# A change to a kernel

A Trainium2 kernel in raw Bass. Each change is traced through the code before it is run; then its result is given, and at the end why.

## The inputs

From the reference program:

~~~python
kernel_name = 'mk_vit_tower_d1_tok_img512_r4_0f24f9'
~~~

The reference program's inputs, by name, type and shape:

~~~text
x: float32 [64, 3, 196, 196]
L0_tok_W: float32 [128, 588]
L0_tok_b: float32 [128]
L0_tok_token: float32 [1, 128]
L0_tok_pos: float32 [197, 128]
L0_attn_Wk: float32 [128, 128]
L0_attn_bk: float32 [128]
L0_attn_Wv: float32 [128, 128]
L0_attn_bv: float32 [128]
L0_attn_Wq: float32 [128, 128]
L0_attn_bq: float32 [128]
L0_attn_Wo: float32 [128, 128]
L0_attn_bo: float32 [128]
L0_ffn_r_w1: float32 [128, 32]
L0_ffn_r_b1: float32 [32]
L0_ffn_r_w2: float32 [32, 3]
L0_ffn_r_b2: float32 [3]
L0_ffn_wq0: float32 [128, 128]
L0_ffn_wk0: float32 [128, 128]
L0_ffn_wv0: float32 [128, 128]
L0_ffn_wo0: float32 [128, 128]
L0_ffn_wq1: float32 [128, 128]
L0_ffn_wk1: float32 [128, 64]
L0_ffn_wv1: float32 [128, 64]
L0_ffn_wo1: float32 [128, 128]
L0_ffn_wq2: float32 [128, 128]
L0_ffn_wk2: float32 [128, 16]
L0_ffn_wv2: float32 [128, 16]
L0_ffn_wo2: float32 [128, 128]
~~~

## The kernel

This version passes the check below. Parts that the changes do not touch are left out, as marked.

~~~python
from contextlib import ExitStack
import concourse.bass as bass
from concourse import mybir
B, C, H, P, D = 64, 3, 196, 14, 128
N = H // P
S = N * N + 1
T = (S + 1) // 2
SP = 2 * T
IN = C * P * P
HEADS, DK = 8, 16
KV = (8, 4, 1)
ROWS = C * P
SHIFTS = 3
STEPS = (P + SHIFTS - 1) // SHIFTS
KROWS = SHIFTS * ROWS
LR, DECAY, EPS = 0.1, 0.9, 1e-05
RING = 16
PEEL = 32
BATCH = 4
SPLIT = 4
BIAS_ROW = SPLIT * DK + 2
CHUNK = 2 * SP
# ... lines 23 to 25 left out
ALU = mybir.AluOpType
ACT = mybir.ActivationFunctionType
AX = mybir.AxisListType
class Image:
    def __init__(self, round_, ring):
        self.round, self.ring = round_, ring
    @property
    def i(self):
        return self.round * RING + self.ring
    def back(self, lag):
        return Image(self.round + (self.ring - lag) // RING, (self.ring - lag) % RING)
    def exists(self):
        return not isinstance(self.round, int) or 0 <= self.i < B
    def has(self, earlier):
        return not isinstance(self.round, int) or self.i >= earlier
    def use(self, places):
        return self.round * (RING // places) + self.ring // places + 1
def run_slots(engine, slot, lag):
    for n in range(PEEL):
        slot(Image(n // RING, n % RING))
    with engine.Fori(PEEL // RING, B // RING) as turn:
        for u in range(RING):
            slot(Image(turn, u))
    for n in range(B, B + lag):
        slot(Image(n // RING, n % RING))
def two(ap):
    return ap.rearrange("p (t e) -> p t e", t=2)
def column(of):
    return of.rearrange("(d a) -> d a", a=1)
def keys(kt):
    return T if kt == 0 else S - T
SHIFTED, PATCHED, TURNED, ADDED, ROUTED = 2, 3, 4, 5, 9
PROJECTED, STACKED, MAXED, TOPPED, MIXING, ENDING, STORED = 10, 11, 12, 13, 14, 15, 16
IMGS, TURNS = 4, 8
def tower(nc, ins, out):
    with ExitStack() as ctx:
        sb = lambda name, shape, dt=F32: ctx.enter_context(nc.sbuf_tensor(name, shape, dt))
        sem = lambda name: ctx.enter_context(nc.semaphore(name))
        image = ins["x"]
        ident = sb("ident", [128, 128])
        w_rows, w_perm = sb("w_rows", [128, IN]), sb("w_perm", [128, STEPS, 128])
# ... lines 67 to 78 left out
        eps, ones = sb("eps", [T, 2]), sb("ones", [T, 2])
        r_w1, r_b1 = sb("r_w1", [D, D // 4]), sb("r_b1", [D // 4, 1])
        r_w1_mean, r_w2, r_b2 = sb("r_w1_mean", [D, D // 4]), sb("r_w2", [D // 4, len(KV)]), sb("r_b2", [1, len(KV)])
        raw = [[sb(f"raw{i}{k}", [D, D if k in "qo" else n * DK]) for k in ("qk" if n == HEADS else "qkv")]
               for i, n in enumerate(KV)]
        sets = sb("sets", [D, len(KV) * 4 * D])
        img = [sb(f"img{j}", [KROWS, N * H]) for j in range(IMGS)]
        cols = [sb(f"cols{j}", [KROWS, STEPS, SP]) for j in range(2)]
# ... lines 87 to 98 left out
        sums = sb("sums", [D, TURNS])
        hidden, logits = sb("hidden", [D // 4, BATCH]), sb("logits", [1, BATCH, len(KV)])
        best, total, rtotal = (sb(x, [1, BATCH]) for x in ("best", "total", "rtotal"))
        less, e = sb("less", [1, BATCH, len(KV)]), sb("e", [1, BATCH, len(KV)])
        chance = sb("chance", [1, BATCH, len(KV)])
        best12, not0, is2, is2_1, chosen = (sb(x, [1, BATCH]) for x in ("best12", "not0", "is2", "is2_1", "chosen"))
        choice = sb("choice", [1, RING], I32)
# ... lines 106 to 108 left out
        qk = [sb(f"qk{j}", [D, 4, SP], F32R) for j in range(2)]
        stack = [sb(f"stack{j}", [BIAS_ROW + 2, HEADS, 2, SP], F32R) for j in range(4)]
        v_ones = [sb(f"v_ones{j}", [T, 2, HEADS, 2 * DK]) for j in range(2)]
        top = sb("top", [T, 2, HEADS])
        top_halves = sb("top_halves", [T, 2, 128])
        top_rows = [sb(f"top_rows{j}", [2 * HEADS, SP], F32R) for j in range(2)]
        prob = sb("prob", [T, 8, CHUNK])
        mix = sb("mix", [D, 2, SP])
# ... lines 117 to 119 left out
        ps = ctx.enter_context(nc.psum_tensor("ps", [128, 8, 512], F32))
        M0, E0, MIX, CX, CY, CZ = 0, 2, 4, 5, 6, 7
        w_rows_in, tok_in, attn_in, ffn_in = sem("w_rows_in"), sem("tok_in"), sem("attn_in"), sem("ffn_in")
        pool_step, dve_step, pe_step, dve_inner = sem("pool_step"), sem("dve_step"), sem("pe_step"), sem("dve_inner")
        w_tok_ready, add_ready, mask_ready, w_kq_ready, w_vo_ready = (
            sem(x) for x in ("w_tok_ready", "add_ready", "mask_ready", "w_kq_ready", "w_vo_ready"))
        img_padded, pads_ready, x_pads_ready, half_ready, cols_padded = (
            sem(x) for x in ("img_padded", "pads_ready", "x_pads_ready", "half_ready", "cols_padded"))
# ... lines 128 to 131 left out
        cols_ready, patches_done, h0_ready, stats1_done, mv1_done = (
            sem(x) for x in ("cols_ready", "patches_done", "h0_ready", "stats1_done", "mv1_done"))
        var1_done, rstd1_done, scaled1_done, shift1_done, norm1_done, kept = (
            sem(x) for x in ("var1_done", "rstd1_done", "scaled1_done", "shift1_done", "norm1_done", "kept"))
        turned1, x1t_ready, z_done, z_ready, scores_done, att_ready = (
            sem(x) for x in ("turned1", "x1t_ready", "z_done", "z_ready", "scores_done", "att_ready"))
# ... lines 138 to 155 left out
        IMG_DMAS, SHIFT_DMAS, STACK_DMAS = 16 * C, 16 * (SHIFTS - 1), 16 * SPLIT
        block = ctx.enter_context(nc.Block())
        def batch_of(b):
            return b.round * (RING // BATCH) + b.ring // BATCH + 1
        @block.sync
        def _(sp):
            sp.dma_start(w_rows[:, :], ins["L0_tok_W"]).then_inc(w_rows_in, 16)
            sp.wait_ge(img_padded, IMGS)
            def shift(b):
                place = img[b.ring % IMGS]
                sp.wait_ge(img_in[b.ring % IMGS], IMG_DMAS * b.use(IMGS))
                for g in range(1, SHIFTS):
                    width = N * H - g * STEPS
                    sp.dma_start(place[g::SHIFTS, 0:width],
                                 place[0::SHIFTS, g * STEPS:N * H]).then_inc(img_shifted[b.ring % IMGS], 16)
            def stack_up(b):
                sp.wait_ge(lo_ready, b.i + 1)
                if b.has(4):
                    sp.wait_ge(e_done, 8 * b.i - 24)
                if b.ring < 4 and not b.has(4):
                    sp.wait_ge(stack_set, 4)
                for s, (q_half, k_half) in enumerate(((0, 2), (0, 3), (1, 2), (1, 3))):
                    sp.dma_start(stack[b.ring % 4][s:SPLIT * DK:SPLIT, :, :, :].bitcast(F32),
                                 qk[b.ring % 2][:, q_half:k_half + 1:k_half - q_half, :].bitcast(F32)
                                 ).then_inc(stacked[b.ring % 4], 16)
            def store(b):
                sp.wait_ge(h2_ready, b.i + 1)
                for t in range(2):
                    sp.dma_start(out[bass.ds(b.i, 1), t * T:t * T + keys(t), :].rearrange("a s e -> (a s) e"),
                                 h1[b.ring][0:keys(t), t, :]).then_inc(stored[b.ring], 16)
            def bias_rows(b):
                sp.wait_ge(top_ready, b.i + 1)
                sp.dma_start(stack[b.ring % 4][BIAS_ROW:BIAS_ROW + 2, :, 0, :].bitcast(F32),
                             top_rows[b.ring % 2][:, :].bitcast(F32)).then_inc(top_in[b.ring % 4], 16)
            def load(b):
                if b.has(IMGS):
                    sp.wait_ge(cols_ready, b.i - IMGS + 1)
                for c in range(C):
                    src = image[bass.ds(b.i, 1), c, :, :].rearrange("a (i p) w -> (a p) i w", p=P)
                    r0 = SHIFTS * P * c
                    sp.dma_start(img[b.ring % IMGS][r0:r0 + SHIFTS * P:SHIFTS, 0:N * H].rearrange("p (i w) -> p i w", w=H),
                                 src).then_inc(img_in[b.ring % IMGS], 16)
            def slot(n):
                plan = [(shift, n.back(SHIFTED)), (stack_up, n.back(STACKED)), (store, n.back(STORED)),
                        (bias_rows, n.back(TOPPED)), (load, n)]
                for step, b in plan:
                    if b.exists():
                        step(b)
            run_slots(sp, slot, STORED)
            for j in range(RING):
                sp.wait_ge(stored[j], 32 * B // RING)
        @block.gpsimd
        def _(pool):
            nc.gpsimd.memset(ident[:, :], 0.0).then_inc(pool_step, 1)
            nc.gpsimd.iota(steps_i[:, 0:2], pattern=[[T, 2]], base=0, channel_multiplier=1).then_inc(pool_step, 1)
            nc.gpsimd.iota(steps_i[:, 2:3], pattern=[[0, 1]], base=-1, channel_multiplier=-1).then_inc(pool_step, 1)
            nc.gpsimd.memset(decay[:, :], DECAY).then_inc(pool_step, 1)
            nc.gpsimd.memset(causal[:, :], LR).then_inc(pool_step, 1)
            nc.gpsimd.memset(eps[:, :], EPS)
            nc.gpsimd.memset(ones[:, :], 1.0)
            nc.gpsimd.memset(half[:, :], -0.5).then_inc(half_ready, 1)
            pool.wait_ge(pool_step, 5)
            nc.gpsimd.affine_select(out=ident[:, :], in_=ident[:, :], compare_op=ALU.not_equal, fill=1.0, base=0,
                                    pattern=[[-1, 128]], channel_multiplier=1).then_inc(pool_step, 1)
            nc.gpsimd.tensor_copy(steps_f[:, :], steps_i[:, :]).then_inc(pool_step, 1)
            nc.gpsimd.affine_select(out=causal[:, :], in_=causal[:, :], compare_op=ALU.is_ge, fill=0.0,
                                    base=-1, pattern=[[1, SP]], channel_multiplier=-1).then_inc(pool_step, 1)
            pool.wait_ge(pool_step, 8)
            nc.gpsimd.tensor_tensor(powers[:, :], decay[:, :], steps_f[:, :], ALU.pow).then_inc(pool_step, 1)
            pool.wait_ge(half_ready, 1)
            def set_stack_rows():
                pool.wait_ge(kept, 1)
                for j in range(4):
                    nc.gpsimd.memset(stack[j][SPLIT * DK:, :, 0, :].bitcast(F32), 0.0)
                    nc.gpsimd.memset(stack[j][SPLIT * DK:, :, 1, :].bitcast(F32), 1.0).then_inc(stack_set, 1)
                pool.wait_ge(stack_set, 4)
            def build_sets():
                pool.wait_ge(ffn_in, 16 * 16)
                for i, n in enumerate(KV):
                    rep = HEADS // n
                    set_of = sets[:, i * 4 * D:(i + 1) * 4 * D].rearrange("p (w e) -> p w e", w=4)
                    nc.gpsimd.tensor_copy(set_of[:, 0, :].rearrange("p (d h) -> p d h", d=DK),
                                          raw[i][0][:, :].rearrange("p (h d) -> p d h", d=DK))
                    for g in range(rep):
                        last = nc.gpsimd.tensor_copy(
                            set_of[:, 1, :].rearrange("p (d r g) -> p d r g", d=DK, g=rep)[:, :, :, g],
                            raw[i][1][:, :].rearrange("p (r d) -> p d r", d=DK))
                        if n == HEADS:
                            continue
                        last = nc.gpsimd.tensor_copy(
                            set_of[:, 2, :].rearrange("p (r g d) -> p r g d", d=DK, g=rep)[:, :, g, :],
                            raw[i][2][:, :].rearrange("p (r d) -> p r d", d=DK))
                last.then_inc(sets_built, 1)
                pool.wait_ge(sets_built, 1)
            def weights_of(b):
                which = pool.value_load(choice[0:1, b.ring:b.ring + 1], min_val=0, max_val=len(KV) - 1)
                return pool.snap(which * 4 * D)
            def copy_qk(b):
                if b.ring % BATCH == 0:
                    pool.wait_ge(chosen_ready, batch_of(b))
                    nc.gpsimd.tensor_tensor(chosen[:, :], is2_1[:, :], not0[:, :], ALU.mult).then_inc(product_ready, 1)
                    pool.wait_ge(half_ready, 1)
                    pool.wait_ge(product_ready, batch_of(b))
                    nc.gpsimd.tensor_copy(choice[:, b.ring:b.ring + BATCH], chosen[:, :]).then_inc(choice_ready, 1)
                    pool.wait_ge(half_ready, 1)
                    pool.wait_ge(choice_ready, batch_of(b))
                first_column = weights_of(b)
                if b.has(2):
                    pool.wait_ge(qk_done, b.i - 1)
                nc.gpsimd.tensor_copy(w_in[b.ring % 2][:, :, :].rearrange("p w e -> p (w e)"),
                                      sets[:, bass.ds(first_column, 2 * D)]).then_inc(w_copied, 1)
            def copy_v(b):
                first_column = weights_of(b)
                if b.has(2):
                    pool.wait_ge(v_done, b.i - 1)
                if b.has(4):
                    pool.wait_ge(fin_done, b.i - 3)
                nc.gpsimd.tensor_copy(wv_in[b.ring % 2][:, :],
                                      sets[:, bass.ds(first_column + 2 * D, D)]).then_inc(wv_copied, 1)
                nc.gpsimd.tensor_copy(wo_in[b.ring % 4][:, :],
                                      sets[:, bass.ds(first_column + 3 * D, D)]).then_inc(wo_copied, 1)
            def spread2(b):
                pool.wait_ge(mv2_done, b.i + 1)
                nc.gpsimd.tensor_tensor(var2[:, :], mv2[:, :, 1], eps[:, :], ALU.add).then_inc(var2_done, 1)
                pool.wait_ge(var2_done, b.i + 1)
                if b.has(1):
                    pool.wait_ge(norm2_done, b.i)
                nc.gpsimd.tensor_tensor(rstd2[:, :], var2[:, :], half[:, :], ALU.pow).then_inc(rstd2_done, 1)
            def normalise1(b):
                pool.wait_ge(mv1_done, b.i + 1)
                if b.has(2):
                    pool.wait_ge(u_done, b.i - 1)
                nc.gpsimd.tensor_tensor(var1[:, :], mv1[:, :, 1], eps[:, :], ALU.add).then_inc(var1_done, 1)
                pool.wait_ge(var1_done, b.i + 1)
                nc.gpsimd.tensor_tensor(rstd1[:, :], var1[:, :], half[:, :], ALU.pow).then_inc(rstd1_done, 1)
                pool.wait_ge(rstd1_done, b.i + 1)
                nc.gpsimd.tensor_tensor(scaled1[:, :], mv1[:, :, 0], rstd1[:, :], ALU.mult).then_inc(scaled1_done, 1)
                pool.wait_ge(scaled1_done, b.i + 1)
                nc.gpsimd.tensor_tensor(shift1[:, :], ones[:, :], scaled1[:, :], ALU.subtract).then_inc(shift1_done, 1)
                pool.wait_ge(half_ready, 1)
                pool.wait_ge(shift1_done, b.i + 1)
                for t in range(2):
                    last = nc.gpsimd.tensor_scalar(xhat1[b.ring % 2][:, t, :], h0[:, t * D:(t + 1) * D],
                                                   rstd1[:, t:t + 1], shift1[:, t:t + 1], ALU.mult, ALU.add)
                last.then_inc(norm1_done, 1)
            def keep_h0(b):
                pool.wait_ge(attn_in, 16 * 9)
                pool.wait_ge(h0_ready, b.i + 1)
                if b.has(RING):
                    pool.wait_ge(stored[b.ring], 32 * b.round)
                nc.gpsimd.tensor_tensor(h1[b.ring][:, :, :], two(h0[:, :]), bo_rows[:, :, :], ALU.add).then_inc(kept, 1)
            def slot(n):
                plan = [(copy_qk, n.back(PROJECTED)), (copy_v, n.back(TOPPED)), (spread2, n.back(ADDED)),
                        (normalise1, n.back(PATCHED)), (keep_h0, n.back(PATCHED))]
                for step, b in plan:
                    if b.exists():
                        step(b)
                if isinstance(n.round, int) and n.i == PATCHED:
                    set_stack_rows()
                if isinstance(n.round, int) and n.i == TURNED:
                    build_sets()
            run_slots(pool, slot, TOPPED)
        @block.tensor
        def _(pe):
            pe.wait_ge(pool_step, 6)
            pe.wait_ge(dve_step, 1)
            for s in range(STEPS):
                last = nc.tensor.transpose(ps[:, s, 0:D], w_perm[:, s, :], ident[:, :])
            last.then_inc(pe_step, 1)
            pe.wait_ge(attn_in, 16 * 9)
            for k in range(3):
                last = nc.tensor.transpose(ps[:, CX, k * D:(k + 1) * D], w_raw[k][:, :], ident[:, :])
            last.then_inc(pe_step, 1)
            pe.wait_ge(dve_step, 2)
            for t in range(2):
                last = nc.tensor.matmul(ps[0:T, CY, t * T:(t + 1) * T], power_wide[:, t, :], ident[0:T, 0:T],
                                        start=True, stop=True)
            last.then_inc(pe_step, 1)
            pe.wait_ge(dve_step, 3)
            nc.tensor.matmul(ps[:, CZ, 0:D], w_bias[1][:, :], w_bias[0][:, :], start=True, stop=True)
            nc.tensor.matmul(ps[:, CZ, D:2 * D], w_bias[2][:, :], wo_attn[:, :], start=True, stop=True).then_inc(pe_step, 1)
            pe.wait_ge(pads_ready, 1)
            pe.wait_ge(w_tok_ready, 1)
            pe.wait_ge(w_vo_ready, 1)
            def patches(b, t):
                if t == 0:
                    pe.wait_ge(cols_ready, b.i + 1)
                    if b.has(1):
                        pe.wait_ge(h0_ready, b.i)
                    last_qk = b.back(PROJECTED + 1 - PATCHED)
                    if last_qk.exists():
                        pe.wait_ge(lo_ready, last_qk.i + 1)
                for s in range(STEPS):
                    last = nc.tensor.matmul(ps[0:T, CX, t * D:(t + 1) * D],
                                            cols[b.ring % 2][:, s, t * T:(t + 1) * T], w_tok[0:KROWS, s, :],
                                            start=(s == 0), stop=(s == STEPS - 1))
                if t == 1:
                    last.then_inc(patches_done, 1)
            def turn_normed1(b):
                pe.wait_ge(norm1_done, b.i + 1)
                if b.has(1):
                    pe.wait_ge(u_ready, b.i)
                for t in range(2):
                    last = nc.tensor.transpose(ps[:, CY, t * T:(t + 1) * T], xhat1[b.ring % 2][:, t, :], ident[0:T, 0:T])
                last.then_inc(turned1, 1)
            def project_z(b):
                pe.wait_ge(x1t_ready, b.i + 1)
                topped = b.back(TOPPED - TURNED)
                if topped.exists():
                    pe.wait_ge(top_ready, topped.i + 1)
                nc.tensor.matmul(ps[:, CY, 0:SP], w_kq[:, :], x1t[:, :], start=True, stop=True).then_inc(z_done, 1)
            def scores(b):
                pe.wait_ge(z_ready, b.i + 1)
                routing = b.back(ROUTED - TURNED)
                if routing.ring % BATCH == 0 and routing.exists():
                    pe.wait_ge(hid_ready, batch_of(routing))
                nc.tensor.matmul(ps[0:T, CY, 0:SP], zt[:, 0:T], x1t[:, :], start=True, stop=True)
                nc.tensor.matmul(ps[0:T, CY, SP:SP + T], zt[:, T:SP], x1t[:, T:SP],
                                 start=True, stop=True).then_inc(scores_done, 1)
            def weigh(b):
                pe.wait_ge(att_ready, b.i + 1)
                xhat = xhat1[b.ring % 2]
                nc.tensor.matmul(ps[:, CY, 0:T], xhat[:, 0, :], att[:, 0:T], start=True, stop=True)
                nc.tensor.matmul(ps[:, CY, T:SP], xhat[:, 0, :], att[:, T:SP], start=True, stop=False)
                nc.tensor.matmul(ps[:, CY, T:SP], xhat[:, 1, :], att[:, SP:SP + T],
                                 start=False, stop=True).then_inc(u_done, 1)
            def attend_out(b):
                pe.wait_ge(u_ready, b.i + 1)
                ended = b.back(ENDING + 1 - ADDED)
                if ended.exists():
                    pe.wait_ge(h2_ready, ended.i + 1)
                elif b.has(1):
                    pe.wait_ge(x2t_ready, b.i)
                for t in range(2):
                    last = nc.tensor.matmul(ps[0:T, CZ, t * D:(t + 1) * D], ut[:, t * T:(t + 1) * T], w_vo[:, :],
                                            start=True, stop=True)
                last.then_inc(out_done, 1)
            def turn_normed2(b):
                pe.wait_ge(norm2_done, b.i + 1)
                ended = b.back(ENDING - ADDED)
                if ended.exists():
                    pe.wait_ge(mixed_ready, ended.i + 1)
                for t in range(2):
                    last = nc.tensor.transpose(ps[:, CZ, t * T:(t + 1) * T], xhat2[:, t, :], ident[0:T, 0:T])
                last.then_inc(turned2, 1)
            def route_hidden(b):
                pe.wait_ge(x2t_ready, b.i + BATCH)
                ended = b.back(ENDING - ROUTED)
                if ended.exists():
                    pe.wait_ge(mix_ready, ended.i + 1)
                if not b.has(BATCH):
                    pe.wait_ge(w1_ready, 1)
                    pe.wait_ge(ffn_in, 16 * 16)
                nc.tensor.matmul(ps[0:D // 4, MIX, 400:400 + BATCH], r_w1_mean[:, :], sums[:, b.ring % TURNS:b.ring % TURNS + BATCH],
                                 start=True, stop=True).then_inc(hid_done, 1)
            def route_logits(b):
                turned = b.back(TURNED - ROUTED)
                if not turned.exists():
                    pe.wait_ge(hid_ready, batch_of(b))
                for j in range(BATCH):
                    at = 400 + j * len(KV)
                    last = nc.tensor.matmul(ps[0:1, MIX, at:at + len(KV)], hidden[:, j:j + 1], r_w2[:, :],
                                            start=True, stop=True)
                last.then_inc(log_done, 1)
            def project_qk(b):
                pe.wait_ge(w_copied, b.i + 1)
                topped = b.back(TOPPED - PROJECTED)
                if topped.exists():
                    pe.wait_ge(v_ready, topped.i + 1)
                else:
                    pe.wait_ge(h0_ready, b.i + 1 + PROJECTED - PATCHED)
                    if b.has(1):
                        pe.wait_ge(lo_ready, b.i)
                nc.tensor.matmul(ps[:, CX, 0:SP], w_in[b.ring % 2][:, 0, :], x2t[b.ring % TURNS][:, :], start=True, stop=True)
                nc.tensor.matmul(ps[:, CX, SP:2 * SP], w_in[b.ring % 2][:, 1, :], x2t[b.ring % TURNS][:, :],
                                 start=True, stop=True).then_inc(qk_done, 1)
            def project_v(b):
                pe.wait_ge(wv_copied, b.i + 1)
                patched = b.back(PATCHED - TOPPED)
                last_qk = b.back(PROJECTED + 1 - TOPPED)
                if patched.exists():
                    pe.wait_ge(h0_ready, patched.i + 1)
                elif last_qk.exists():
                    pe.wait_ge(lo_ready, last_qk.i + 1)
                else:
                    pe.wait_ge(v_ready, b.i)
                for t in range(2):
# ... lines 443 to 445 left out
            def max_scores(b, c):
                if c == 0:
                    pe.wait_ge(stacked[b.ring % 4], STACK_DMAS * b.use(4))
                if b.has(1) or c >= 2:
                    pe.wait_ge(m_read, 8 * b.i + c - 1)
                qt = c // 4
                for j in range(2):
                    h = 2 * (c % 4) + j
                    last = nc.tensor.matmul(ps[0:T, M0 + c % 2, j * SP:(j + 1) * SP],
                                            stack[b.ring % 4][0:BIAS_ROW, h, 0, qt * T:(qt + 1) * T],
                                            stack[b.ring % 4][0:BIAS_ROW, h, 1, :], start=True, stop=True)
                last.then_inc(m_done, 1)
            def turn_top(b):
                pe.wait_ge(split_done, b.i + 1)
                if b.has(1):
                    pe.wait_ge(top_ready, b.i)
                added = b.back(ADDED - TOPPED)
                if added.exists():
                    pe.wait_ge(u_ready, added.i + 1)
                for t in range(2):
                    last = nc.tensor.transpose(ps[:, CY, SP + t * T:SP + (t + 1) * T], top_halves[:, t, :], ident[0:T, 0:T])
                last.then_inc(top_turned, 1)
            def key_scores(b, c):
                if c == 0:
                    pe.wait_ge(top_in[b.ring % 4], 16 * b.use(4))
                if b.has(1) or c >= 2:
                    pe.wait_ge(exp_done, 8 * b.i + c - 1)
                kt = (c // 2) % 2
                for j in range(2):
                    h = 4 * (c // 4) + 2 * (c % 2) + j
                    last = nc.tensor.matmul(ps[0:T, E0 + c % 2, j * SP:(j + 1) * SP],
                                            stack[b.ring % 4][:, h, 1, kt * T:(kt + 1) * T],
                                            stack[b.ring % 4][:, h, 0, :], start=True, stop=True)
                last.then_inc(e_done, 1)
            def mix_values(b, g):
                if g == 0:
                    routed = b.back(ROUTED - MIXING)
                    if routed.ring % BATCH == 0 and routed.exists():
                        pe.wait_ge(log_ready, batch_of(routed))
                    pe.wait_ge(v_ready, b.i + 1)
# ... lines 486 to 496 left out
            def row_mix(b):
                pe.wait_ge(mix_ready, b.i + 1)
                added = b.back(ADDED - ENDING)
                if added.exists():
                    pe.wait_ge(h1_ready, added.i + 1)
                elif b.has(1):
                    pe.wait_ge(h2_ready, b.i)
                for t in range(2):
                    for g in range(2):
                        at = (2 * t + g) * D
                        last = nc.tensor.transpose(ps[0:T, CZ, at:at + D], mix[:, g, t * T:(t + 1) * T], ident[:, :])
                last.then_inc(mix_rowed, 1)
            def turn_mixed(b):
                pe.wait_ge(mixed_ready, b.i + 1)
                for t in range(2):
                    last = nc.tensor.transpose(ps[:, CZ, SP + t * T:SP + (t + 1) * T], mixed[:, t, :], ident[0:T, 0:T])
                last.then_inc(mixed_turned, 1)
            def project_out(b):
                pe.wait_ge(mixed_t_ready, b.i + 1)
                pe.wait_ge(wo_copied, b.i + 1)
                added = b.back(ADDED - ENDING)
                if added.exists():
                    pe.wait_ge(x2t_ready, added.i + 1)
                for t in range(2):
                    last = nc.tensor.matmul(ps[0:T, CZ, t * D:(t + 1) * D], mixed_t[:, t * T:(t + 1) * T],
                                            wo_in[b.ring % 4][:, :], start=True, stop=True)
                last.then_inc(fin_done, 1)
            def slot(n):
                patched, turned, added = n.back(PATCHED), n.back(TURNED), n.back(ADDED)
                projected, maxed, topped = n.back(PROJECTED), n.back(MAXED), n.back(TOPPED)
                mixing, ending = n.back(MIXING), n.back(ENDING)
                routing = n.back(ROUTED) if n.back(ROUTED).ring % BATCH == 0 else Image(-1, 0)
                plan = [
                    (max_scores, maxed, 0), (key_scores, mixing, 0), (max_scores, maxed, 1), (key_scores, mixing, 1),
                    (attend_out, added), (turn_top, topped), (turn_normed1, turned), (patches, patched, 0),
                    (mix_values, ending, 1),
                    (max_scores, maxed, 2), (key_scores, mixing, 2), (max_scores, maxed, 3), (key_scores, mixing, 3),
                    (patches, patched, 1), (project_z, turned), (row_mix, ending), (route_hidden, routing),
                    (max_scores, maxed, 4), (key_scores, mixing, 4), (max_scores, maxed, 5), (key_scores, mixing, 5),
                    (scores, turned), (route_logits, routing), (project_v, topped), (turn_normed2, added),
                    (turn_mixed, ending), (mix_values, mixing, 0),
                    (max_scores, maxed, 6), (key_scores, mixing, 6), (max_scores, maxed, 7), (key_scores, mixing, 7),
                    (project_qk, projected), (weigh, turned), (project_out, ending),
                ]
                for step, b, *which in plan:
                    if b.exists():
                        step(b, *which)
            run_slots(pe, slot, ENDING)
        @block.vector
        def _(dve):
# ... lines 547 to 559 left out
            last.then_inc(dve_step, 1)
            dve.wait_ge(pool_step, 9)
            nc.vector.tensor_copy(power_wide[:, :, :], powers[:, 0:2].unsqueeze(2).to_broadcast([T, 2, T])).then_inc(dve_step, 1)
            nc.vector.memset(x1t[:, S:SP], 0.0)
# ... lines 564 to 580 left out
            dve.wait_ge(dve_inner, 3)
            for k in range(3):
                last = nc.vector.tensor_scalar(w_shift[:, k:k + 1], w_shift[:, k:k + 1], b_raw[k][:, :], 1.0 / D,
                                               ALU.subtract, ALU.mult)
            last.then_inc(dve_inner, 1)
            dve.wait_ge(dve_inner, 4)
            for k in range(3):
                last = nc.vector.tensor_scalar(w_bias[k][:, :], ps[:, CX, k * D:(k + 1) * D], w_shift[:, k:k + 1], None,
                                               ALU.subtract)
            last.then_inc(dve_step, 1)
            dve.wait_ge(pe_step, 3)
            nc.vector.scalar_tensor_tensor(mask[:, 0:SP], ps[0:T, CY, 0:SP], powers[:, 2:3], causal[:, :], ALU.mult, ALU.mult)
            nc.vector.scalar_tensor_tensor(mask[:, SP:SP + T], ps[0:T, CY, 0:T], powers[:, 2:3], causal[:, 0:T],
                                           ALU.mult, ALU.mult).then_inc(mask_ready, 1)
            dve.wait_ge(mask_ready, 1)
            dve.wait_ge(add_ready, 1)
            dve.wait_ge(x_pads_ready, 1)
            dve.wait_ge(halves_set, 1)
            nc.vector.memset(w_shift[:, 0:1], 0.0).then_inc(pads_ready, 1)
            def tokens(b):
                dve.wait_ge(patches_done, b.i + 1)
                if b.has(1):
                    dve.wait_ge(kept, b.i)
                    dve.wait_ge(norm1_done, b.i)
                nc.vector.tensor_tensor(two(h0[:, :]), two(ps[0:T, CX, 0:2 * D]), add_rows[:, :, :],
                                        ALU.add).then_inc(h0_ready, 1)
                dve.wait_ge(h0_ready, b.i + 1)
                for t in range(2):
                    last = nc.vector.bn_stats(stats1[:, t, :], h0[:, t * D:(t + 1) * D])
                last.then_inc(stats1_done, 1)
                dve.wait_ge(add_ready, 1)
                dve.wait_ge(stats1_done, b.i + 1)
                for t in range(2):
                    last = nc.vector.bn_aggr(mv1[:, t, :], stats1[:, t, :])
                last.then_inc(mv1_done, 1)
                if not b.has(1):
                    dve.wait_ge(ffn_in, 16 * 16)
                    nc.vector.tensor_scalar(r_w1_mean[:, :], r_w1[:, :], 1.0 / S, None, ALU.mult).then_inc(w1_ready, 1)
            def mask_scores(b):
                dve.wait_ge(scores_done, b.i + 1)
                if b.has(1):
                    dve.wait_ge(u_done, b.i)
                nc.vector.tensor_tensor(att[:, :], ps[0:T, CY, 0:SP + T], mask[:, :], ALU.mult).then_inc(att_ready, 1)
            def add_attention(b):
                dve.wait_ge(out_done, b.i + 1)
                dve.wait_ge(kept, b.i + 1)
                nc.vector.tensor_tensor(h1[b.ring][:, :, :], two(ps[0:T, CZ, 0:2 * D]), h1[b.ring][:, :, :], ALU.add).then_inc(h1_ready, 1)
                dve.wait_ge(add_ready, 1)
                dve.wait_ge(h1_ready, b.i + 1)
                for t in range(2):
                    last = nc.vector.bn_stats(stats2[:, t, :], h1[b.ring][:, t, :])
                last.then_inc(stats2_done, 1)
                dve.wait_ge(add_ready, 1)
                dve.wait_ge(stats2_done, b.i + 1)
                for t in range(2):
                    last = nc.vector.bn_aggr(mv2[:, t, :], stats2[:, t, :])
                last.then_inc(mv2_done, 1)
            def normalise2(b):
                dve.wait_ge(rstd2_done, b.i + 1)
                if b.has(1):
                    dve.wait_ge(turned2, b.i)
                for t in range(2):
                    last = nc.vector.tensor_scalar(xhat2[:, t, :], h1[b.ring][:, t, :],
                                                   mv2[:, t, 0:1], rstd2[:, t:t + 1], ALU.subtract, ALU.mult)
                last.then_inc(norm2_done, 1)
            def route_relu(b):
                dve.wait_ge(hid_done, batch_of(b))
                if b.has(BATCH):
                    dve.wait_ge(log_done, batch_of(b) - 1)
                nc.vector.tensor_scalar(hidden[:, :], ps[0:D // 4, MIX, 400:400 + BATCH], r_b1[:, :], 0.0,
                                        ALU.add, ALU.max).then_inc(hid_ready, 1)
            def route_bias(b):
                dve.wait_ge(log_done, batch_of(b))
                if b.has(BATCH):
                    dve.wait_ge(chosen_ready, batch_of(b) - 1)
                nc.vector.tensor_tensor(logits[:, :, :], ps[0:1, MIX, 400:400 + BATCH * len(KV)].rearrange("p (j k) -> p j k", j=BATCH),
                                        r_b2[:, :].unsqueeze(1).to_broadcast([1, BATCH, len(KV)]), ALU.add).then_inc(log_ready, 1)
                dve.wait_ge(log_ready, batch_of(b))
                nc.vector.tensor_reduce(best[:, :], logits[:, :, :], AX.X, ALU.max).then_inc(best_ready, 1)
                dve.wait_ge(best_ready, batch_of(b))
                nc.vector.tensor_tensor(less[:, :, :], logits[:, :, :], best[:, :].unsqueeze(2).to_broadcast([1, BATCH, len(KV)]),
                                        ALU.subtract).then_inc(less_done, 1)
            def choose(b):
# ... lines 664 to 668 left out
                dve.wait_ge(route_step, done + 2)
                nc.vector.tensor_tensor(chance[:, :, :], e[:, :, :], rtotal[:, :].unsqueeze(2).to_broadcast([1, BATCH, len(KV)]),
                                        ALU.mult).then_inc(route_step, 1)
                dve.wait_ge(route_step, done + 3)
# ... lines 673 to 680 left out
            def maximum(b, c):
                dve.wait_ge(m_done, 8 * b.i + c + 1)
                if c == 0 and b.has(1):
                    dve.wait_ge(split_done, b.i)
                columns = ps[0:T, M0 + c % 2, 0:CHUNK].rearrange("p (h s) -> p h s", h=2)[:, :, 0:S]
                nc.vector.tensor_reduce(top[:, c // 4, 2 * (c % 4):2 * (c % 4) + 2], columns, AX.X, ALU.max,
                                        negate=True).then_inc(m_read, 1)
            def low_halves(b):
                dve.wait_ge(hi_ready, b.i + 1)
                nc.vector.tensor_tensor(qk[b.ring % 2][:, 1::2, :], two(ps[:, CX, 0:2 * SP]),
                                        qk[b.ring % 2][:, 0::2, :].bitcast(F32), ALU.subtract).then_inc(lo_ready, 1)
            def split_top(b):
                dve.wait_ge(m_read, 8 * b.i + 8)
                if b.has(1):
                    dve.wait_ge(top_turned, b.i)
                nc.vector.tensor_copy(top_halves[:, :, 0:HEADS].bitcast(F32R), top[:, :, :]).then_inc(split_hi, 1)
                dve.wait_ge(split_hi, b.i + 1)
                nc.vector.tensor_tensor(top_halves[:, :, HEADS:2 * HEADS], top[:, :, :], top_halves[:, :, 0:HEADS],
                                        ALU.subtract).then_inc(split_done, 1)
            def normalise(b):
                dve.wait_ge(mix_rowed, b.i + 1)
                view = ps[0:T, CZ, :].rearrange("p (x c) -> p x c", c=2 * DK)
                nc.vector.reciprocal(rsum[:, :], view[:, :, DK]).then_inc(rsum_done, 1)
                dve.wait_ge(rsum_done, b.i + 1)
                if b.has(1):
                    dve.wait_ge(mixed_turned, b.i)
                nc.vector.tensor_tensor(mixed[:, :, :].rearrange("p t (x c) -> p (t x) c", c=DK), view[:, :, 0:DK],
                                        rsum[:, :].unsqueeze(2).to_broadcast([T, 16, DK]),
                                        ALU.mult).then_inc(mixed_ready, 1)
            def finish(b):
                dve.wait_ge(fin_done, b.i + 1)
                nc.vector.tensor_tensor(h1[b.ring][:, :, :], two(ps[0:T, CZ, 0:2 * D]), h1[b.ring][:, :, :], ALU.add).then_inc(h2_ready, 1)
            def slot(n):
                patched, turned, added = n.back(PATCHED), n.back(TURNED), n.back(ADDED)
                projected, maxed, ending = n.back(PROJECTED), n.back(MAXED), n.back(ENDING)
                routing = n.back(ROUTED) if n.back(ROUTED).ring % BATCH == 0 else Image(-1, 0)
                choosing = n.back(ROUTED + 1) if n.back(ROUTED + 1).ring % BATCH == 0 else Image(-1, 0)
                plan = [(choose, choosing), (maximum, maxed, 0), (maximum, maxed, 1), (add_attention, added),
                        (maximum, maxed, 2), (maximum, maxed, 3), (normalise2, added), (tokens, patched),
                        (normalise, ending), (route_relu, routing), (maximum, maxed, 4), (maximum, maxed, 5),
                        (route_bias, routing), (mask_scores, turned), (maximum, maxed, 6), (maximum, maxed, 7),
                        (split_top, maxed), (finish, ending), (low_halves, projected)]
                for step, b, *which in plan:
                    if b.exists():
                        step(b, *which)
            run_slots(dve, slot, ENDING)
        @block.scalar
        def _(act):
            for to, name in ((w_raw[0], "Wq"), (w_raw[1], "Wk"), (w_raw[2], "Wv"), (wo_attn, "Wo")):
                act.dma_start(to[:, :], ins[f"L0_attn_{name}"]).then_inc(attn_in, 16)
            for to, name in zip(b_raw, ("bq", "bk", "bv")):
                act.dma_start(to[:, :], column(ins[f"L0_attn_{name}"])).then_inc(attn_in, 16)
            for t in range(2):
                act.dma_start(bo_rows[:, t, :], ins["L0_attn_bo"].partition_broadcast(T)).then_inc(attn_in, 16)
            act.dma_start(pos_rows[:, 0, :], ins["L0_tok_pos"][0:T, :]).then_inc(tok_in, 16)
            act.dma_start(pos_rows[0:S - T, 1, :], ins["L0_tok_pos"][T:S, :]).then_inc(tok_in, 16)
            act.dma_start(plus_rows[0:1, 0, :], ins["L0_tok_token"]).then_inc(tok_in, 16)
            act.dma_start(plus_rows[1:T, 0, :], ins["L0_tok_b"].partition_broadcast(T - 1)).then_inc(tok_in, 16)
            act.dma_start(plus_rows[0:S - T, 1, :], ins["L0_tok_b"].partition_broadcast(S - T)).then_inc(tok_in, 16)
            act.wait_ge(pe_step, 1)
            nc.scalar.activation(w_tok[:, :, :], ps[:, 0:STEPS, 0:D], ACT.Copy).then_inc(w_tok_ready, 1)
            act.wait_ge(pe_step, 4)
            nc.scalar.activation(w_kq[:, :], ps[:, CZ, 0:D], ACT.Copy)
            nc.scalar.activation(w_vo[:, :], ps[:, CZ, D:2 * D], ACT.Copy).then_inc(w_vo_ready, 1)
            for to, name in ((r_w1, "r_w1"), (r_w2, "r_w2")):
                act.dma_start(to[:, :], ins[f"L0_ffn_{name}"]).then_inc(ffn_in, 16)
            act.dma_start(r_b1[:, :], column(ins["L0_ffn_r_b1"])).then_inc(ffn_in, 16)
            act.dma_start(r_b2[:, :], ins["L0_ffn_r_b2"].rearrange("(a k) -> a k", a=1)).then_inc(ffn_in, 16)
            for i in range(len(KV)):
                set_of = sets[:, i * 4 * D:(i + 1) * 4 * D].rearrange("p (w e) -> p w e", w=4)
                act.dma_start(raw[i][0][:, :], ins[f"L0_ffn_wq{i}"]).then_inc(ffn_in, 16)
                act.dma_start(raw[i][1][:, :], ins[f"L0_ffn_wk{i}"]).then_inc(ffn_in, 16)
                v_to = set_of[:, 2, :] if KV[i] == HEADS else raw[i][2][:, :]
                act.dma_start(v_to, ins[f"L0_ffn_wv{i}"]).then_inc(ffn_in, 16)
                act.dma_start(set_of[:, 3, :], ins[f"L0_ffn_wo{i}"]).then_inc(ffn_in, 16)
            act.wait_ge(x_pads_ready, 1)
            act.wait_ge(cols_padded, 2)
            act.wait_ge(ones_set, 1)
            def patch_columns(b, part):
                if part == 0:
                    act.wait_ge(img_in[b.ring % IMGS], IMG_DMAS * b.use(IMGS))
                    act.wait_ge(img_shifted[b.ring % IMGS], SHIFT_DMAS * b.use(IMGS))
                    if b.has(2):
                        act.wait_ge(patches_done, b.i - 1)
                first, end = ((0, 3), (3, STEPS))[part]
                last = nc.scalar.activation(cols[b.ring % 2][:, first:end, 1:S],
                                            img[b.ring % IMGS][:, :].rearrange("p (t w) -> p w t", w=P)[:, first:end, :],
                                            ACT.Copy)
                if part == 1:
                    last.then_inc(cols_ready, 1)
            def keep_x1t(b):
                act.wait_ge(turned1, b.i + 1)
                if b.has(1):
                    act.wait_ge(scores_done, b.i)
                nc.scalar.activation(x1t[:, 0:S], ps[:, CY, 0:S], ACT.Copy).then_inc(x1t_ready, 1)
            def keep_z(b):
                act.wait_ge(z_done, b.i + 1)
                if b.has(1):
                    act.wait_ge(scores_done, b.i)
                nc.scalar.activation(zt[:, :], ps[:, CY, 0:SP], ACT.Copy).then_inc(z_ready, 1)
            def keep_u(b):
                act.wait_ge(u_done, b.i + 1)
                if b.has(1):
                    act.wait_ge(out_done, b.i)
                nc.scalar.activation(ut[:, :], ps[:, CY, 0:SP], ACT.Copy).then_inc(u_ready, 1)
            def keep_x2t(b):
                act.wait_ge(turned2, b.i + 1)
                if b.has(TURNS):
                    act.wait_ge(v_done, b.i - TURNS + 1)
                nc.scalar.activation(x2t[b.ring % TURNS][:, 0:S], ps[:, CZ, 0:S], ACT.Copy,
                                     accum_out=sums[:, b.ring % TURNS:b.ring % TURNS + 1]).then_inc(x2t_ready, 1)
            def route_exp(b):
                act.wait_ge(less_done, batch_of(b))
                nc.scalar.activation(e[:, :, :], less[:, :, :], ACT.Exp).then_inc(e_ready, 1)
            def high_halves(b):
                act.wait_ge(qk_done, b.i + 1)
                if b.has(2):
                    act.wait_ge(stacked[(b.ring - 2) % 4], STACK_DMAS * b.back(2).use(4))
                nc.scalar.activation(qk[b.ring % 2][:, 0::2, :], two(ps[:, CX, 0:2 * SP]), ACT.Copy).then_inc(hi_ready, 1)
            def exponent(b, c):
                act.wait_ge(e_done, 8 * b.i + c + 1)
                if b.has(1):
                    act.wait_ge(pv_done, 2 * b.i - (1 if c < 4 else 0))
                nc.scalar.activation(prob[:, c, :], ps[0:T, E0 + c % 2, 0:CHUNK], ACT.Exp,
                                     scale=DK ** -0.5).then_inc(exp_done, 1)
            def top_row(b):
                act.wait_ge(top_turned, b.i + 1)
                if b.has(2):
                    act.wait_ge(top_in[(b.ring - 2) % 4], 16 * b.back(2).use(4))
                nc.scalar.activation(top_rows[b.ring % 2][:, :], ps[0:2 * HEADS, CY, SP:2 * SP], ACT.Copy).then_inc(top_ready, 1)
            def keep_v(b):
                act.wait_ge(v_done, b.i + 1)
                if b.has(2):
                    act.wait_ge(pv_done, 2 * (b.i - 1))
                nc.scalar.activation(v_ones[b.ring % 2][:, :, :, 0:DK],
                                     ps[0:T, CX, 0:2 * D].rearrange("p (t h d) -> p t h d", t=2, d=DK),
                                     ACT.Copy).then_inc(v_ready, 1)
            def keep_mix(b):
                act.wait_ge(pv_done, 2 * (b.i + 1))
                if b.has(1):
                    act.wait_ge(mix_rowed, b.i)
                nc.scalar.activation(mix[:, :, :].rearrange("p g s -> p (g s)"), ps[:, MIX, 0:2 * SP],
                                     ACT.Copy).then_inc(mix_ready, 1)
            def keep_mixed_t(b):
                act.wait_ge(mixed_turned, b.i + 1)
                if b.has(1):
                    act.wait_ge(fin_done, b.i)
                nc.scalar.activation(mixed_t[:, :], ps[:, CZ, SP:2 * SP], ACT.Copy).then_inc(mixed_t_ready, 1)
            def slot(n):
                shifted, turned, added = n.back(SHIFTED), n.back(TURNED), n.back(ADDED)
                projected, topped, mixing, ending = n.back(PROJECTED), n.back(TOPPED), n.back(MIXING), n.back(ENDING)
                routing = n.back(ROUTED) if n.back(ROUTED).ring % BATCH == 0 else Image(-1, 0)
                plan = [(exponent, mixing, 0), (exponent, mixing, 1), (keep_x1t, turned), (top_row, topped),
                        (keep_mix, ending),
                        (exponent, mixing, 2), (exponent, mixing, 3), (keep_z, turned), (patch_columns, shifted, 0),
                        (exponent, mixing, 4), (exponent, mixing, 5), (keep_v, topped), (keep_mixed_t, ending),
                        (keep_x2t, added),
                        (exponent, mixing, 6), (exponent, mixing, 7), (route_exp, routing), (high_halves, projected),
                        (keep_u, turned), (patch_columns, shifted, 1)]
                for step, b, *which in plan:
                    if b.exists():
                        step(b, *which)
            run_slots(act, slot, ENDING)
def build(nc, ins, out):
    tower(nc, ins, out)
INPUTS = ["x", "L0_tok_W", "L0_tok_b", "L0_tok_token", "L0_tok_pos",
          "L0_attn_Wk", "L0_attn_bk", "L0_attn_Wv", "L0_attn_bv", "L0_attn_Wq", "L0_attn_bq", "L0_attn_Wo", "L0_attn_bo",
          "L0_ffn_r_w1", "L0_ffn_r_b1", "L0_ffn_r_w2", "L0_ffn_r_b2",
          "L0_ffn_wq0", "L0_ffn_wk0", "L0_ffn_wv0", "L0_ffn_wo0",
          "L0_ffn_wq1", "L0_ffn_wk1", "L0_ffn_wv1", "L0_ffn_wo1",
          "L0_ffn_wq2", "L0_ffn_wk2", "L0_ffn_wv2", "L0_ffn_wo2"]
def kernel(**inputs):
# ... lines 853 to 855 left out
    nc = bacc.Bacc("TRN2", target_bir_lowering=False, num_devices=1)
    arrays, ins = {}, {}
    for name in INPUTS:
        a = np.ascontiguousarray(inputs[name])
        arrays[f"in_{name}"] = a
        ins[name] = nc.dram_tensor(f"in_{name}", a.shape, mybir.dt.from_np(a.dtype), kind="ExternalInput").ap()
    out = nc.dram_tensor("out", (B, S, D), F32, kind="ExternalOutput").ap()
    build(nc, ins, out)
    return run_bass_kernel_spmd(nc, [arrays], core_ids=[0]).results[0]["out"]
~~~

## The check

Each version is built for the chip and then run in the instruction-level simulator with its race detector on. The run must end, and the outputs must be finite and agree with the reference within bounds. A version can fail by a data race, a semaphore race, a deadlock, NaN or inf, wrong values, a read of memory that it has not written, or a refusal by the build. The simulator fills memory that was never written with NaN and refuses most reads of bytes that still belong to an earlier tile. The race detector takes semaphore waits and drains, with what follows from them, as order. Queue order serves between TensorE's matmuls and transposes, except in the row-tile case below; on another engine it does not order a compute instruction's write after an earlier compute instruction's read, whatever the distance. It also counts as data races, when nothing orders them, two engines on one PSUM bank and 32-partition quadrant, reads included; two matmuls from different row tiles of one tiling mode into one bank and quadrant; and two Pool instructions in which different Q7 cores both read or both write the same 16 partitions, the cores being counted from each operand's start partition. A wait on an engine's compute instruction covers its earlier compute instructions. Most reads of SBUF or PSUM bytes last written under another tensor's name are refused, padding included.

## Change 1, to the kernel above

~~~diff
--- before.py
+++ after.py
@@ -195,12 +195,33 @@
                     r0 = SHIFTS * P * c
                     sp.dma_start(img[b.ring % IMGS][r0:r0 + SHIFTS * P:SHIFTS, 0:N * H].rearrange("p (i w) -> p i w", w=H),
                                  src).then_inc(img_in[b.ring % IMGS], 16)
+            def ffn_weights(i):
+                set_of = sets[:, i * 4 * D:(i + 1) * 4 * D].rearrange("p (w e) -> p w e", w=4)
+                sp.dma_start(raw[i][0][:, :], ins[f"L0_ffn_wq{i}"]).then_inc(ffn_in, 16)
+                sp.dma_start(raw[i][1][:, :], ins[f"L0_ffn_wk{i}"]).then_inc(ffn_in, 16)
+                v_to = set_of[:, 2, :] if KV[i] == HEADS else raw[i][2][:, :]
+                sp.dma_start(v_to, ins[f"L0_ffn_wv{i}"]).then_inc(ffn_in, 16)
+                sp.dma_start(set_of[:, 3, :], ins[f"L0_ffn_wo{i}"]).then_inc(ffn_in, 16)
+            def routing_weights():
+                for to, name in ((r_w1, "r_w1"), (r_w2, "r_w2")):
+                    sp.dma_start(to[:, :], ins[f"L0_ffn_{name}"]).then_inc(ffn_in, 16)
+                sp.dma_start(r_b1[:, :], column(ins["L0_ffn_r_b1"])).then_inc(ffn_in, 16)
+                sp.dma_start(r_b2[:, :], ins["L0_ffn_r_b2"].rearrange("(a k) -> a k", a=1)).then_inc(ffn_in, 16)
             def slot(n):
-                plan = [(shift, n.back(SHIFTED)), (stack_up, n.back(STACKED)), (store, n.back(STORED)),
+                shifted = n.back(SHIFTED)
+                if isinstance(n.round, int) and n.i == 1:
+                    shifted = n.back(1)
+                if isinstance(n.round, int) and n.i == SHIFTED:
+                    shifted = Image(-1, 0)
+                plan = [(shift, shifted), (stack_up, n.back(STACKED)), (store, n.back(STORED)),
                         (bias_rows, n.back(TOPPED)), (load, n)]
                 for step, b in plan:
                     if b.exists():
                         step(b)
+                if isinstance(n.round, int) and 3 <= n.i < 3 + len(KV):
+                    ffn_weights(n.i - 3)
+                if isinstance(n.round, int) and n.i == 3 + len(KV):
+                    routing_weights()
             run_slots(sp, slot, STORED)
             for j in range(RING):
                 sp.wait_ge(stored[j], 32 * B // RING)
@@ -224,7 +245,7 @@
             nc.gpsimd.tensor_tensor(powers[:, :], decay[:, :], steps_f[:, :], ALU.pow).then_inc(pool_step, 1)
             pool.wait_ge(half_ready, 1)
             def set_stack_rows():
-                pool.wait_ge(kept, 1)
+                pool.wait_ge(pool_step, 9)
                 for j in range(4):
                     nc.gpsimd.memset(stack[j][SPLIT * DK:, :, 0, :].bitcast(F32), 0.0)
                     nc.gpsimd.memset(stack[j][SPLIT * DK:, :, 1, :].bitcast(F32), 1.0).then_inc(stack_set, 1)
@@ -310,10 +331,9 @@
                 for step, b in plan:
                     if b.exists():
                         step(b)
-                if isinstance(n.round, int) and n.i == PATCHED:
-                    set_stack_rows()
-                if isinstance(n.round, int) and n.i == TURNED:
+                if isinstance(n.round, int) and n.i == ROUTED - 2:
                     build_sets()
+            set_stack_rows()
             run_slots(pool, slot, TOPPED)
         @block.tensor
         def _(pe):
@@ -613,7 +633,7 @@
                 for t in range(2):
                     last = nc.vector.bn_aggr(mv1[:, t, :], stats1[:, t, :])
                 last.then_inc(mv1_done, 1)
-                if not b.has(1):
+                if isinstance(b.round, int) and b.i == 4:
                     dve.wait_ge(ffn_in, 16 * 16)
                     nc.vector.tensor_scalar(r_w1_mean[:, :], r_w1[:, :], 1.0 / S, None, ALU.mult).then_inc(w1_ready, 1)
             def mask_scores(b):
@@ -742,17 +762,6 @@
             act.wait_ge(pe_step, 4)
             nc.scalar.activation(w_kq[:, :], ps[:, CZ, 0:D], ACT.Copy)
             nc.scalar.activation(w_vo[:, :], ps[:, CZ, D:2 * D], ACT.Copy).then_inc(w_vo_ready, 1)
-            for to, name in ((r_w1, "r_w1"), (r_w2, "r_w2")):
-                act.dma_start(to[:, :], ins[f"L0_ffn_{name}"]).then_inc(ffn_in, 16)
-            act.dma_start(r_b1[:, :], column(ins["L0_ffn_r_b1"])).then_inc(ffn_in, 16)
-            act.dma_start(r_b2[:, :], ins["L0_ffn_r_b2"].rearrange("(a k) -> a k", a=1)).then_inc(ffn_in, 16)
-            for i in range(len(KV)):
-                set_of = sets[:, i * 4 * D:(i + 1) * 4 * D].rearrange("p (w e) -> p w e", w=4)
-                act.dma_start(raw[i][0][:, :], ins[f"L0_ffn_wq{i}"]).then_inc(ffn_in, 16)
-                act.dma_start(raw[i][1][:, :], ins[f"L0_ffn_wk{i}"]).then_inc(ffn_in, 16)
-                v_to = set_of[:, 2, :] if KV[i] == HEADS else raw[i][2][:, :]
-                act.dma_start(v_to, ins[f"L0_ffn_wv{i}"]).then_inc(ffn_in, 16)
-                act.dma_start(set_of[:, 3, :], ins[f"L0_ffn_wo{i}"]).then_inc(ffn_in, 16)
             act.wait_ge(x_pads_ready, 1)
             act.wait_ge(cols_padded, 2)
             act.wait_ge(ones_set, 1)
~~~

### Trace

1. The diff, in order.
   - SP: new `ffn_weights(i)` (`raw`, `sets`, `ffn_in`) and `routing_weights()` (`r_w1`, `r_w2`, `r_b1`, `r_b2`, `ffn_in`).
   - SP slot: the shift of image 0 moves from slot 2 to slot 1 (`img[0]`, `img_shifted[0]`). Weight loads go at the ends of slots 3, 4, 5 and 6.
   - Pool: `set_stack_rows` waits on `pool_step` 9 instead of `kept` 1, and is called before `run_slots`.
   - Pool: `build_sets` moves from slot 4 to slot 7.
   - DVE: the write of `r_w1_mean` moves from image 0 to image 4 (`w1_ready`).
   - ACT: its 16 `ffn_in` DMAs are removed.

2. Count of `ffn_in`. `ffn_weights` issues 4 DMAs for each of i = 0, 1, 2, which is 12. `routing_weights` issues 2 + 1 + 1 = 4. That makes 16 DMAs of 16, so 256. The waits are all `wait_ge(ffn_in, 16 * 16)`, in `build_sets`, `tokens` and `route_hidden`. Only the full total meets them, so overlapping completions cannot pass one early. The DMAs are plain copies with unchanged access patterns. The Trainium skill's DMA page makes both SP and ACT HWDGE issuers, so SP is legal. In the tail n.i is 64 to 79 and in `Fori` the round is not an int, so nothing is issued twice.

3. The early shift. At n.i = 1, `n.back(1)` is Image(0, 0). `shift` waits `img_in[0] >= 48`, and load(0) in slot 0 issued exactly three DMAs of 16. At n.i = 2, `Image(-1, 0)` has i = -16 and `exists()` is false, so image 0 is shifted once. Slot 3 shifts image 1 as before. `img_shifted[0]` reaches 32, which matches `SHIFT_DMAS * b.use(IMGS)` = 32. Can load(4) overwrite `img[0]` while the shift reads it? It waits `cols_ready >= 1`, whose ACT producer waited `img_shifted[0] >= 32`. Loads 1 to 3 use other places. The padding wait `img_padded` precedes all of this on SP. Closed.

4. Do the SP weight loads meet an earlier accessor? `raw`, `r_w1`, `r_w2`, `r_b1` and `r_b2` have no printed earlier writer or reader. In `sets`, the DMAs write plane 3 of each set and plane 2 of set 0. Pool fills planes 0, 1 and, for i = 1, 2, plane 2, after the 256 wait. The bytes are disjoint, and the wait covers the `raw` reads.

5. Deadlock through SP, whose slot 6 must be reached for 256. Load(4), load(5) and load(6) wait `cols_ready` at 1, 2 and 3.
   - `cols_ready` 3 is image 2, in ACT slot 4. Before it in that slot stand `keep_x1t(0)`, `keep_z(0)` and `keep_u(0)`.
   - `keep_x1t(0)` needs `turned1` 1, which needs `norm1_done` 1 from Pool slot 3. `keep_u(0)` needs `weigh(0)` in PE slot 4, which needs `att_ready` 1 from DVE slot 4.
   - `patch_columns` for image 2 needs `patches_done >= 1`, from PE slot 3.
   - Pool first waits on `ffn_in` at the end of slot 7 and DVE inside slot 7. Slots 3 and 4 of neither need the weights.
   The chain has no cycle.

6. Slot 7 itself. DVE `tokens(4)` needs `patches_done >= 5`, so `cols_ready` 5, which is ACT slot 6 with image 4 loaded in SP slot 4 and shifted in SP slot 6. DVE raises `h0_ready` and `mv1_done` to 5 before its `ffn_in` wait, so Pool's `normalise1(4)` and `keep_h0(4)` proceed. DVE `normalise2(2)` needs `spread2(2)`, which Pool runs in slot 7 ahead of `build_sets`. SP slot 6 depends on neither engine's wait in slot 7. Closed.

7. `build_sets` at the end of Pool slot 7: the first reader of `sets` is `copy_qk(0)` in slot 10. The `sets_built` wait stands between. For `copy_v`, slot 13, the same wait serves.

8. `r_w1_mean`. The condition holds only for image 4, n = 7. The reader is `route_hidden(0)` in PE slot 9, with `wait_ge(w1_ready, 1)` and `wait_ge(ffn_in, 256)`. DVE reaches slot 7 without waiting on PE's slot 9. Later batches follow on the same PE. `r_b1` and `r_b2` are read by DVE in slot 9, after its own 256 wait in slot 7; `r_w2` by PE after its wait.

9. Did the removed DVE wait at image 0 carry order from ACT's prologue? `tokens(0)` reads bank CX after `patches_done`, and PE waited `w_tok_ready` and `w_vo_ready` before any patch. That still orders ACT's prologue PSUM reads ahead of DVE's first image. Closed.

10. The Pool rows. `stack[j][SPLIT * DK:]` covers partitions 64 to 67, starting at 64. Counted from the operand's start, Q7 core 0 writes them. Earlier Pool writes such as `ident`, `causal`, `eps` and `powers` start at partition 0 and cover partitions 64 to 79 with core 4. Unordered, that pair would count as a race, and the Trainium skill's GPSIMD page says program order is no barrier between Q7 cores. Does the new wait suffice where `kept` once stood? The increments of `pool_step` are five, then three, then one on `powers`: total 9. The wait for 9 therefore needs `powers`, the last Pool instruction before the memsets, and covers the earlier ones. `half_ready` was also awaited.
    Among the eight memsets the start partition is 64 each time, so the cores agree, and the two planes are disjoint. Afterwards `pool.wait_ge(stack_set, 4)` is met only by the last memset and covers all before slot 0's work. Both sides are ordered.

11. Other users of those rows. `stack_up(0)` in SP slot 11 waits `stack_set >= 4`; it writes partitions 0 to 63. `bias_rows(0)` in slot 13 writes partitions 66 and 67 and follows that SP wait. PE reads only after `stacked` and `top_in`. The DVE prologue lines are partly left out; no printed line there touches `stack`.

12. Did Pool's old `kept >= 1` or the earlier `ffn_in` wait protect Pool scratch? Rewriting `rstd1` and `shift1` for image 1 follows `mv1_done >= 2`; DVE's `tokens(1)` had waited `norm1_done >= 1` first, covering image 0's reads. `scaled1` is read by the shift op, covered the same way. `var1` is covered by `rstd1_done`. For `var2`, DVE's `normalise2(b-1)` waits `rstd2_done` before `mv2_done` of b. None leans on the moved waits.

13. ACT after the removal: no printed ACT wait used `ffn_in`. `w_vo_ready` still precedes its pad waits. Of the partly left-out places (`choose`, `kernel`, `mix_values`, `project_v`), no line changes, and their inputs are ordered as before.

14. Weighing: no fault was found. The riskiest new access is the early memset of partitions 64 to 67 by another Q7 core than the one that wrote those partitions in the prologue; `pool.wait_ge(pool_step, 9)` closes it before, and `pool.wait_ge(stack_set, 4)` after. The late weight loads are closed by the 256 waits, with no cycle through SP. The forecast is that the version passes.

Verdict before the run: it passes the check (chance of passing: 93 in 100).

### Result

The version passed the check. It also gave the right result on a Trainium2 chip.

## Why change 1 passed

A near version failed with a data race:

~~~text
RaceCondition: Serialization hazard (Pool instruction with Q7 core 4 writing SBUF partitions 64-79 then Pool instruction with Q7 core 0 writing SBUF partitions 64-79): the earlier instruction is Pool instruction #17 and engine Pool is only synchronized with Pool instructions through #16 when the current instruction issues; two Q7 cores both reading, or both writing, the same 16 SBUF partitions at the same time can corrupt data and hang the Pool engine (seen on trn2 hardware). Make the Pool engine wait for the earlier instruction's completion before it issues the current one.
Earlier instruction:
[cut]
~~~

From that version to this one:

~~~diff
--- before.py
+++ after.py
@@ -246,4 +246,5 @@
             pool.wait_ge(half_ready, 1)
             def set_stack_rows():
+                pool.wait_ge(pool_step, 9)
                 for j in range(4):
                     nc.gpsimd.memset(stack[j][SPLIT * DK:, :, 0, :].bitcast(F32), 0.0)
~~~

The easiest place to break was the early `set_stack_rows()`. Its memsets address `stack[j][SPLIT * DK:]`, partitions 64 to 67 from start 64, so Q7 core 0 writes them. The Pool prologue just before works from partition 0 on 99 or 128 partitions, so core 4 writes 64 to 79. The message states the rule: the Pool engine must wait for the earlier instruction's completion. The skill's GPSIMD page agrees that consecutive Pool instructions are no barrier between cores.

The near version differs only by lacking `pool.wait_ge(pool_step, 9)`. Its run found core 4 writing, then core 0 writing, with synchronisation only through #16 and the earlier write at #17. That is likely the `powers` `tensor_tensor`, issued after the wait for 8; the message's operand lines are cut. The count is 5 + 3 + 1 = 9, so the added wait needs `powers` complete. In the older kernel `pool.wait_ge(kept, 1)` did this, since `kept` comes from a later Pool instruction.

The moved weights hold too: 12 + 4 DMAs give 256, the value every `ffn_in` wait asks for, and SP reaches slot 6 with no dependence on the waits in slot 7.

The trace in hindsight. The forecast was right. Step 10 decided it: it named core 4 against core 0 on partitions 64 to 79, counted `pool_step` to 9, and closed the pair with the wait that the near version lacks. The pass settles, for the simulator, the deadlock doubts of steps 5 and 6 and the scratch-buffer order of step 12. Steps 11 and 13 touch left-out lines (the DVE prologue, `choose`, `kernel`, `mix_values`, `project_v`) and rest on no printed line there using `stack` or changing.

To carry over. When Pool memsets that start at partition 64 move up behind prologue instructions that start at partition 0, count the Q7 cores from each operand's start and check for a wait that the last earlier Pool instruction's increment must meet, here `pool_step` 9 rather than 8.
